# A change to a kernel

A Trainium2 kernel in raw Bass. Each change is traced through the code before it is run; then its result is given, and at the end why.

## The inputs

From the reference program:

~~~python
kernel_name = 'mk_gps_d2_gnn_r16_37ac4c'
~~~

The reference program's inputs, by name, type and shape:

~~~text
x: float32 [3125, 256]
src: int32 [103125]
dst: int32 [103125]
edge_type_8: int32 [103125]
L0_gnn_theta_w: float32 [256, 256]
L0_gnn_theta_b: float32 [256]
L0_gnn_phi_w: float32 [256, 256]
L0_gnn_phi_b: float32 [256]
L0_mix_W_qkv: float32 [256, 768]
L0_mix_b_qkv: float32 [768]
L0_mix_W_out: float32 [256, 256]
L0_mix_b_out: float32 [256]
L0_ffn_Wr: float32 [256, 8]
L0_ffn_br: float32 [8]
L0_ffn_W1: float32 [8, 256, 512]
L0_ffn_b1: float32 [8, 512]
L0_ffn_W2: float32 [8, 512, 256]
L0_ffn_b2: float32 [8, 256]
L0_ffn_gamma: float32 [256]
L0_ffn_beta: float32 [256]
L1_gnn_basis: float32 [4, 256, 256]
L1_gnn_comp: float32 [8, 4]
L1_gnn_loop_w: float32 [256, 256]
L1_gnn_h_bias: float32 [256]
L1_gnn_ln_gamma: float32 [256]
L1_gnn_ln_beta: float32 [256]
L1_mix_W_qkv: float32 [256, 384]
L1_mix_W_out: float32 [128, 256]
L1_mix_b_out: float32 [256]
L1_ffn_gamma: float32 [256]
L1_ffn_beta: float32 [256]
L1_ffn_Wr: float32 [256, 8]
L1_ffn_br: float32 [8]
L1_ffn_W1: float32 [8, 256, 512]
L1_ffn_b1: float32 [8, 512]
L1_ffn_W2: float32 [8, 512, 256]
L1_ffn_b2: float32 [8, 256]
~~~

## The kernel

This version passes the check below. Parts that the changes do not touch are left out, as marked.

~~~python
import concourse.bass as bass
from concourse import mybir
from contextlib import ExitStack
F32 = mybir.dt.float32
I32 = mybir.dt.int32
U32 = mybir.dt.uint32
ALU = mybir.AluOpType
ACT = mybir.ActivationFunctionType
AX = mybir.AxisListType.X
N, D = 3125, 256
NODE_P, NT = 125, 25
GRP = 5
NG = NT // GRP
DK = D // 128
EDGES = 103125
LANES = 128
RING = 16
# ... lines 18 to 20 left out
ROUNDS = STEPS // RING
EMPTY = LANES * STEPS
# ... lines 23 to 29 stand in the diff
LN_EPS = 1e-5
assert NODE_P * NT == N and LANES * STEPS > EDGES and TAIL == RING // 2 and SLOT_BLOCKS % TURN == 0
class Own:
    def __init__(self, eng, sem):
        self.eng, self.sem, self.done = eng, sem, 0
    def step(self, ins):
        ins.then_inc(self.sem, 1)
        self.done = self.done + 1
    def settle(self):
        self.eng.wait_ge(self.sem, self.done)
    def link(self, ins):
        self.step(ins)
        self.settle()
    def loop(self, i, start, per):
        self.base, self.per = self.done, per
        self.done = (i - start) * per + self.base
    def left(self, turns):
        self.done = self.base + turns * self.per
def free(g, u, slots):
    before = slots if u >= slots else GRP - max(w for w in range(GRP) if w % slots == u) + u
# ... lines 50 to 52 left out
def hold(eng, K, sem, value):
    eng.wait_ge(sem, value).then_inc(K.waits_passed, 1)
def variances(nc, K, own, tiles, n, act_asks):
    S, P = K.S[:NODE_P, tiles, :], NODE_P
# ... lines 57 to 64 left out
    P = NODE_P
# ... lines 66 to 71 left out
def setup(nc, K, sem):
# ... lines 73 to 76 left out
    xs_ready, xs_free, xt_psum, xt_free, xt_copied = (sem(n) for n in ("xs_ready", "xs_free", "xt_psum", "xt_free", "xt_copied"))
# ... lines 78 to 80 left out
    P = NODE_P
    PS, A = K.PS, K.arena
# ... lines 83 to 87 left out
    rows = K.G[:, 0:15, :].rearrange("p s d -> p (s d)")[:P, 0:GRP * 768]
    cg = K.arena[:P, 2 * NT * D + STEPS + 256:2 * NT * D + STEPS + 256 + GRP * STEPS].rearrange("p (s k) -> p s k", s=GRP)
    with nc.Block() as block:
        @block.sync
        def _(sp):
            sp.dma_start(dsti, K.in_dst).then_inc(loaded_e, 16)
            for g in range(NG):
                tiles = slice(g * GRP, (g + 1) * GRP)
                sp.dma_start(K.X[:P, tiles, :], K.in_x.rearrange("(p t) d -> p t d", t=NT)[:, tiles, :]).then_inc(loaded_x[g], 16)
# ... lines 97 to 221 left out
        self.base = K.landed_total
# ... lines 223 to 236 left out
def gather_sync(nc, K, sp, L):
    def one(i, steps, first):
        for b in range(steps // HB):
            sp.wait_ge(L.folded, i * RING + HB * (b + 1))
            sp.dma_start(K.hist3[:, bass.ds(i * RING + b * HB, HB), :], K.G[:, b * HB:(b + 1) * HB, :]
                         ).then_inc(L.written[b], 16)
            if steps == RING and b % 2 == 1:
                stage_index(nc, K, sp, L, i + 1, b // 2)
    gather_rounds(sp, one)
def gather_pool(nc, K, pool, L):
    def one(i, steps, first):
        for s in range(steps):
            if s % (RING // 2) == 0:
                hold(pool, K, L.index_staged[s // (RING // 2)], i * 16 + 16)
            if s % HB == 0 and not first:
                hold(pool, K, L.written[s // HB], i * 16)
                hold(pool, K, L.folded, (i - 1) * RING + s + HB + 1)
            if first and s == RING - 1:
                pool.wait_ge(L.folded, 1)
            nc.gpsimd.indirect_dma_start(K.G[:, s, :], None, L.table,
                                         bass.IndirectOffsetOnAxis(ap=K.index_sb[:, s:s + 1], axis=0)
                                         ).then_inc(K.landed[s], 16)
    gather_rounds(pool, one)
def gather_fold(nc, K, v, L, i, steps, first, beside=None):
# ... lines 261 to 274 left out
        last = nc.tensor.transpose(K.PS[:, 0, k * 128:(k + 1) * 128], K.G[:, TAIL - 1, k * 128:(k + 1) * 128], K.ident[:])
# ... lines 276 to 278 left out
        last = nc.tensor.transpose(K.PS[:, 1, k * 128:(k + 1) * 128], K.trail[:, k, 0:LANES], K.ident[:])
# ... lines 280 to 315 left out
def gather0_mix0(nc, K, sem):
# ... lines 317 to 325 left out
    P, PS, A = NODE_P, K.PS, K.arena
    K2 = A[:P, 0:NT * D].rearrange("p (t d) -> p t d", d=D)
    K.dst_part = K2
# ... lines 329 to 335 left out
    wqk = piece(DK * 512).rearrange("p (k n) -> p k n", k=DK)
    wv, wvT, wout = (piece(DK * D).rearrange("p (k n) -> p k n", k=DK) for _ in range(3))
    K.KVW = KVW = piece(DK * D).rearrange("p (k n) -> p k n", k=DK)
    K.wE = wE = piece(DK * 512).rearrange("p (k n) -> p k n", k=DK)
    kvT = piece(DK * D).rearrange("p (k n) -> p k n", k=DK)
    K.trail = piece(DK * (1 + LANES)).rearrange("p (k n) -> p k n", k=DK)
    K.rowE = piece(512)[0:1, :]
# ... lines 343 to 351 left out
    with nc.Block() as block:
# ... lines 353 to 368 left out
        def _(act):
# ... lines 370 to 372 left out
            with act.Fori(0, NG) as g:
                for u in range(GRP):
                    nc.scalar.copy(K.xTs[:, u], K.XT[:, :, bass.ds((g * GRP + u) * P, P)]).then_inc(x_staged, 1)
# ... lines 376 to 393 left out
            with act.Fori(0, NG) as g:
                for u in range(GRP):
                    nc.scalar.copy(K.xTs[:, u], K.XT[:, :, bass.ds((g * GRP + u) * P, P)]).then_inc(x_staged, 1)
# ... lines 397 to 405 left out
            nc.scalar.activation(K.nrm[:, 2:4], K.nrm[:, 0:2], ACT.Sqrt).then_inc(norm_root, 1)
            act.wait_ge(acc_free, NT + GRP)
            act.sem_inc(ae_free, GRP)
            with act.Fori(0, NG) as g:
                for u in range(GRP):
# ... lines 411 to 414 left out
                    nc.scalar.copy(K.xTs[:, u], K.XT[:, :, cols]).then_inc(x_staged, 1)
                    nc.scalar.copy(K.ys[:, u, 0:DK * P].rearrange("p (k n) -> p k n", k=DK), K.Q2T[:, :, cols]).then_inc(q_staged, 1)
                for u in range(GRP):
                    t = g * GRP + u
                    hold(act, K, mix_added, t + 1)
                    nc.scalar.copy(tile_of(K.dst_part, t), PS[:P, u, 0:D]).then_inc(ae_free, 1)
        @block.tensor
        def _(pe):
            pe.wait_ge(centred, 1)
            with pe.Fori(0, NG) as g:
                for u in range(GRP):
                    t = g * GRP + u
                    pe.wait_ge(x_staged, t + 1)
# ... lines 428 to 430 left out
                    nc.tensor.matmul(PS[:P, u, :], K.ones[0:1, 0:P], rowqkv[:, 0:512], start=False, stop=True).then_inc(qk_psum, 1)
                for u in range(GRP):
# ... lines 433 to 435 left out
                    for k in range(DK):
                        last = nc.tensor.transpose(PS[:, 5 + u % 3, k * P:(k + 1) * P], K.xs[:P, u, k * 128:(k + 1) * 128], K.ident[:P, :P])
                    last.then_inc(q2T_psum, 1)
# ... lines 439 to 445 stand in the diff
                    pe.wait_ge(x_staged, t + 1 + NT)
                    pe.wait_ge(v_free, free(g, u, 3))
                    for k in range(DK):
                        nc.tensor.matmul(PS[:P, u % 3, 0:D], K.xTs[:, u, k, :], wv[:, k, :], start=k == 0, stop=False)
                    nc.tensor.matmul(PS[:P, u % 3, 0:D], K.ones[0:1, 0:P], rowqkv[:, 512:768], start=False, stop=True).then_inc(v_psum, 1)
                for u in range(GRP):
                    t = g * GRP + u
                    pe.wait_ge(vk_ready, t + 1)
                    for k in range(DK):
                        nc.tensor.matmul(PS[:, 5, k * D:(k + 1) * D], K.xs[:P, u, k * 128:(k + 1) * 128],
                                         K2[:, bass.ds(t, 1), :].rearrange("p a d -> p (a d)"), start=False, stop=False)
                        last = nc.tensor.matmul(PS[:, 6, k:k + 1], K.ys[:P, u, k * 128:(k + 1) * 128], K.ones[:P, 0:1],
# ... lines 458 to 464 stand in the diff
                    nc.tensor.matmul(PS[:, 3, k * D:(k + 1) * D], wvT[:, d, k * 128:(k + 1) * 128], wout[:, d, :], start=d == 0, stop=d == DK - 1)
# ... lines 466 to 474 left out
            with pe.Fori(0, NG) as g:
                for u in range(GRP):
                    t = g * GRP + u
                    pe.wait_ge(x_staged, t + 1 + 2 * NT)
# ... lines 479 to 481 left out
                    nc.tensor.matmul(PS[:P, u, :], K.ones[0:1, 0:P], K.rowE, start=False, stop=True).then_inc(ae_psum, 1)
# ... lines 483 to 491 left out
        @block.vector
# ... lines 493 to 499 stand in the diff
            v.wait_ge(cnt_back, 16)
# ... lines 501 to 523 left out
            nc.vector.tensor_copy(K.nrm[:, 0:2], PS[:, 6, 0:2]).then_inc(kv_copied, 1)
# ... lines 525 to 536 left out
            with v.Fori(0, NG) as g:
                def constant_part(s):
                    u, X = s // 3, K.X[:P]
                    if s % 3 == 0 and u < GRP:
                        t = g * GRP + u
                        v.wait_ge(ae_psum, t + 1)
                        nc.vector.tensor_tensor(tile_of(X, t), tile_of(X, t), PS[:P, u, D:2 * D], ALU.add).then_inc(mix_added, 1)
                def attention_part(s):
                    u, X = s // 3, K.X[:P]
# ... lines 546 to 570 left out
def tile_of(buf, t):
    return buf[:, bass.ds(t, 1), :].rearrange("p a d -> p (a d)")
def col(buf, t):
    return buf[:NODE_P, bass.ds(t, 1)]
def ends0(nc, K, sem):
    m_used, summed = sem("e0_m_used"), sem("e0_summed")
    P, G, X = NODE_P, K.G, K.X[:NODE_P]
    base = list(K.landed_total)
# ... lines 579 to 623 left out
def add_normed_vector(nc, K, v, own, a, gamma, normed):
    P, X = NODE_P, K.X[:NODE_P]
# ... lines 626 to 638 left out
def experts0(nc, K, sem):
# ... lines 640 to 642 left out
     h_psum, h_ready, y_psum, y_free, asks_a, gives_a, asks_x, gives_x, loaded_next, comp_psum) = (sem("f0_" + n) for n in names)
    P, PS, A, XT = NODE_P, K.PS, K.arena, K.XT
# ... lines 645 to 653 left out
    b2 = [piece(D)[:P] for _ in range(2)]
# ... lines 655 to 669 left out
    K.relW = A[:, ARENA - DK * E8 * D:ARENA].rearrange("p (k n) -> p k n", k=DK)
# ... lines 671 to 674 left out
    K.srcf = srcf = Gf[:, 4 * DK * D:4 * DK * D + IC]
# ... lines 676 to 682 left out
    base = list(K.landed_total)
    CAP = -(-N * 5 // (4 * E8))
    with nc.Block() as block:
# ... lines 686 to 780 left out
        def _(v):
# ... lines 782 to 846 left out
            def experts_sum(g):
# ... lines 848 to 851 left out
                hold(v, K, own.sem, own.done)
# ... lines 853 to 856 left out
                for u in range(GRP):
                    t = g * GRP + u
                    hold(v, K, own.sem, own.done)
                    hold(v, K, y_psum, t + 1)
                    nc.vector.tensor_tensor(tile_of(a, t), tile_of(a, t), PS[:P, 5 + u % 3, 0:D], ALU.add).then_inc(y_free, 1)
# ... lines 862 to 867 left out
            def normed_sum(g):
# ... lines 869 to 873 left out
                hold(v, K, own.sem, own.done)
                own.step(nc.vector.tensor_tensor(a[:, tiles, :], a[:, tiles, :], group_rows(gb[:P, 0:D]), ALU.mult))
                hold(v, K, own.sem, own.done)
                own.step(nc.vector.tensor_tensor(K.X[:P, tiles, :], K.X[:P, tiles, :], a[:, tiles, :], ALU.add))
                hold(v, K, own.sem, own.done)
# ... lines 879 to 893 left out
            normed_sum(NG - 1)
    for s in range(8):
        K.landed_total[s] += 16
def relations(nc, K, sem):
    names = "xs_ready xt_psum xt_free x_staged act_free dve_free act_full index_stored staged_free".split()
    (xs_ready, xt_psum, xt_free, x_staged, act_free, dve_free, act_full, index_stored, staged_free) = (
        sem("r_" + n) for n in names)
    chunk_psum = [sem(f"r_chunk_psum{c}") for c in range(4)]
    stored = [sem(f"r_stored{u}") for u in range(GRP)]
    P, PS, A, XT = NODE_P, K.PS, K.arena, K.XT
    RW = E8 * D
    W = K.relW
    H = A[:P, 0:GRP * RW].rearrange("p (s n) -> p s n", s=GRP)
    assert GRP * RW <= ARENA - DK * RW
    def groups(eng, group):
        group(0, True, False)
        with eng.Fori(1, NG - 1) as g:
            group(g, False, False)
        group(NG - 1, False, True)
# ... lines 913 to 919 stand in the diff
                for u in range(GRP):
                    t = g * GRP + u
                    sp.wait_ge(act_full, t + 1)
                    sp.wait_ge(dve_free, 1 + t)
                    sp.dma_start(K.htab.rearrange("(p t r) d -> p t (r d)", t=NT, r=E8)[:, bass.ds(t, 1), :].rearrange("p a n -> p (a n)"),
                                 H[:, u, :]).then_inc(stored[u], 16)
            for u in range(GRP):
                sp.wait_ge(stored[u], 16 * NG)
            sp.wait_ge(index_stored, 16)
        @block.scalar
        def _(act):
            def staged(t, u):
                hold(act, K, xt_psum, t + 1)
                pt = PS[:, u % 2, 0:DK * P].rearrange("p (k n) -> p k n", k=DK)
                nc.scalar.copy(K.xTs[:, u], pt).then_inc(x_staged, 1)
                nc.scalar.copy(XT[:, :, bass.ds(t * P, P)], pt).then_inc(xt_free, 1)
            def group(g, first, last):
                for u in range(GRP):
                    t = g * GRP + u
                    if not first:
                        act.wait_ge(stored[u], g * 16)
                    for c in range(2):
                        act.wait_ge(chunk_psum[c], t + 1)
                        copied = nc.scalar.copy(H[:, u, c * 512:(c + 1) * 512], PS[:P, 2 + c, :])
                        copied.then_inc(act_free if c == 0 else act_full, 1)
# ... lines 945 to 951 left out
        def _(pe):
            def transposed(t, u, start):
                pe.wait_ge(xs_ready, t + 1)
                if not start:
                    pe.wait_ge(xt_free, t if u == 0 else t - 1)
                for k in range(DK):
                    last_k = nc.tensor.transpose(PS[:, u % 2, k * P:(k + 1) * P], K.xs[:P, u, k * 128:(k + 1) * 128], K.ident[:P, :P])
                last_k.then_inc(xt_psum, 1)
            def group(g, first, last):
                for u in range(GRP):
                    t = g * GRP + u
                    pe.wait_ge(x_staged, t + 1)
                    for c in range(4):
                        if not (first and u == 0):
                            pe.wait_ge((act_free, act_full, staged_free, dve_free)[c], t)
                        for k in range(DK):
                            last_k = nc.tensor.matmul(PS[:P, 2 + c, :], K.xTs[:, u, k, :], W[:, k, c * 512:(c + 1) * 512], start=k == 0, stop=k == DK - 1)
                        last_k.then_inc(chunk_psum[c], 1)
# ... lines 970 to 975 left out
        def _(v):
            def normalised(t, u):
                nc.vector.tensor_scalar(K.xs[:P, u], tile_of(K.X[:P], t), col(K.rstd, t), col(K.nmr, t), ALU.mult, ALU.add).then_inc(xs_ready, 1)
            def group(g, first, last):
                for u in range(GRP):
# ... lines 981 to 984 left out
                    if not first:
                        v.wait_ge(stored[u], g * 16)
                    for c in (2, 3):
                        v.wait_ge(chunk_psum[c], t + 1)
                        nc.vector.tensor_copy(H[:, u, c * 512:(c + 1) * 512], PS[:P, 2 + c, :]).then_inc(staged_free if c == 2 else dve_free, 1)
            for u in range(GRP):
                normalised(u, u)
            groups(v, group)
def gather1_mix1(nc, K, sem):
    L = K.pass1 = Pass(K, sem, "sum", K.htab, K.index1, K.keep, ALU.mult, ALU.add, K.lane_keep, 0.0)
    names = """loaded x_staged kq_psum kq_free v_psum v_free kq_done max_ready exp_ready kT_psum kT_free acc_free ctx_done
               ctx_ready ctxT_psum ctxT_ready w_psum end_weights q_staged ae_psum ae_free mix_added""".split()
    (loaded, x_staged, kq_psum, kq_free, v_psum, v_free, kq_done, max_ready, exp_ready, kT_psum, kT_free, acc_free, ctx_done,
# ... lines 998 to 1000 left out
    P, PS, A, XT = NODE_P, K.PS, K.arena, K.XT
# ... lines 1002 to 1013 left out
    K.trail = piece(DK * (1 + LANES)).rearrange("p (k n) -> p k n", k=DK)
    kmax, ksum, kfac = piece(1), piece(NT), piece(1)
    K.own_part = piece(NT * D)[:P].rearrange("p (t d) -> p t d", d=D)
# ... lines 1017 to 1021 left out
    with nc.Block() as block:
# ... lines 1023 to 1034 left out
        def _(act):
# ... lines 1036 to 1038 left out
            with act.Fori(0, NG) as g:
                for u in range(GRP):
                    nc.scalar.copy(K.xTs[:, u], XT[:, :, bass.ds((g * GRP + u) * P, P)]).then_inc(x_staged, 1)
                for u in range(GRP):
                    t = g * GRP + u
                    hold(act, K, kq_psum, t + 1)
                    nc.scalar.copy(KQ[:, :, bass.ds(t * P, P)], PS[:, u, 0:2 * P].rearrange("p (a n) -> p a n", a=2)).then_inc(kq_free, 1)
                    hold(act, K, v_psum, t + 1)
                    nc.scalar.copy(tile_of(V, t), PS[:P, 5 + u % 3, 0:128]).then_inc(v_free, 1)
            act.wait_ge(max_ready, 1)
            with act.Fori(0, NG) as g:
# ... lines 1050 to 1054 left out
                for u in range(GRP):
# ... lines 1056 to 1058 left out
                    nc.scalar.copy(K.xs[:P, u, 0:128], PS[:P, u % 3, 0:128]).then_inc(kT_free, 1)
            act.sem_inc(ae_free, GRP)
            with act.Fori(0, NG) as g:
                for u in range(GRP):
                    t = g * GRP + u
                    hold(act, K, ae_free, t + 1)
                    nc.scalar.copy(K.xTs[:, u], XT[:, :, bass.ds(t * P, P)]).then_inc(x_staged, 1)
                    nc.scalar.copy(K.ys[:, u, 128:128 + P], KQ[:, 0, bass.ds(t * P, P)]).then_inc(q_staged, 1)
                for u in range(GRP):
                    t = g * GRP + u
                    hold(act, K, mix_added, t + 1)
                    nc.scalar.copy(tile_of(K.own_part, t), PS[:P, u, 0:D]).then_inc(ae_free, 1)
        @block.tensor
        def _(pe):
            pe.wait_ge(loaded, 16 * len(loads))
            with pe.Fori(0, NG) as g:
                for u in range(GRP):
                    t = g * GRP + u
                    pe.wait_ge(x_staged, t + 1)
# ... lines 1078 to 1084 left out
                    for k in range(DK):
                        last = nc.tensor.matmul(PS[:P, 5 + u % 3, 0:128], K.xTs[:, u, k, :], wqkv[:, k, 256:384], start=k == 0, stop=k == DK - 1)
# ... lines 1087 to 1093 stand in the diff
                    pe.wait_ge(exp_ready, t + 1)
                    pe.wait_ge(kT_free, free(g, u, 3))
                    nc.tensor.transpose(PS[:P, u % 3, 0:128], K.ys[:, u, 0:P], K.ident[:]).then_inc(kT_psum, 1)
                for u in range(GRP):
# ... lines 1098 to 1104 stand in the diff
            nc.tensor.matmul(PS[:, 6, 0:D], ctxT, wout, start=True, stop=True).then_inc(w_psum, 1)
            pe.wait_ge(end_weights, 1)
            with pe.Fori(0, NG) as g:
                for u in range(GRP):
# ... lines 1109 to 1111 left out
                    pe.wait_ge(x_staged, t + 1 + NT)
# ... lines 1113 to 1115 left out
                    nc.tensor.matmul(PS[:P, u, D:2 * D], K.ys[:, u, 128:128 + P], Wmix, start=False, stop=True).then_inc(ae_psum, 1)
# ... lines 1117 to 1119 left out
        def _(v):
# ... lines 1121 to 1135 left out
            v.wait_ge(ctx_done, 1)
# ... lines 1137 to 1150 left out
            with v.Fori(0, NG) as g:
                def mix_part(s):
                    u, X = s // 3, K.X[:P]
                    if s % 3 == 0 and u < GRP:
                        t = g * GRP + u
                        v.wait_ge(ae_psum, t + 1)
                        nc.vector.tensor_tensor(tile_of(X, t), tile_of(X, t), PS[:P, u, D:2 * D], ALU.add).then_inc(mix_added, 1)
# ... lines 1158 to 1164 left out
def ends1(nc, K, sem):
    names = "loaded m_used gelu_done asks gives stats_ready normed".split()
    loaded, m_used, gelu_done, asks, gives, stats_ready, normed = (sem("e1_" + n) for n in names)
    P, G, a = NODE_P, K.G, K.own_part
    base = list(K.landed_total)
    gamma = K.wphi[:, 0, :]
    with nc.Block() as block:
        @block.sync
        def _(sp):
            sp.dma_start(gamma, K.ins["gamma_beta1"][:, 0:D].broadcast_to([128, D])).then_inc(loaded, 16)
# ... lines 1175 to 1178 left out
        def _(act):
            with act.Fori(0, NG) as g:
                for u in range(GRP):
                    t = g * GRP + u
                    hold(act, K, m_used, t + 1)
                    nc.scalar.activation(tile_of(a, t), K.xs[:P, u], ACT.Gelu).then_inc(gelu_done, 1)
# ... lines 1185 to 1188 left out
        def _(v):
# ... lines 1190 to 1193 left out
            with v.Fori(0, NG) as g:
                own.loop(g, 0, GRP)
                for u in range(GRP):
# ... lines 1197 to 1199 left out
                    nc.vector.tensor_tensor(K.xs[:P, u], G[:P, u, :], tile_of(a, t), ALU.add).then_inc(m_used, 1)
# ... lines 1201 to 1208 left out
            add_normed_vector(nc, K, v, own, a, gamma, normed)
    ends_taken(K)
# ... lines 1211 to 1222 stand in the diff
        def piece(n):
            at[0] += n
            assert at[0] <= buf.shape[1]
# ... lines 1226 to 1232 left out
    b2 = piece(E8 * D).rearrange("p (e d) -> p e d", e=E8)
# ... lines 1234 to 1242 left out
    before, rowi = piece(128), piece(128).bitcast(I32)
# ... lines 1244 to 1246 left out
    count, base_row, partf = piece(E8)[:P], piece(E8)[:P], piece(1)
    slotf = piece(NT)[:P]
# ... lines 1249 to 1263 stand in the diff
    big = [(W1[:, :, 0:DK * F], ins["ffn1_W1"].rearrange("(e p) n -> p e n", p=128)),
           (W1[:, :, DK * F:W1_WORDS], ins["ffn1_b1"].rearrange("(e p) n -> p e n", p=128)),
# ... lines 1266 to 1270 left out
    def groups(eng, one):
        with eng.Fori(0, NG // 2) as h:
            one(h * 2, K.xs)
            one(h * 2 + 1, K.ys)
# ... lines 1275 to 1284 stand in the diff
        @block.sync
        def _(sp):
            for dst, src in loads:
                sp.dma_start(dst, src).then_inc(loaded, 16)
# ... lines 1289 to 1298 stand in the diff
            sp.wait_ge(out_stored, 16 * NG)
        @block.gpsimd
        def _(pool):
            nc.gpsimd.iota(K.ranki[:P], pattern=[[0, NT], [-1, E8]], base=E8, channel_multiplier=0).then_inc(consts, 1)
            nc.gpsimd.iota(rowi, pattern=[[1, 128]], base=0, channel_multiplier=0).then_inc(consts, 1)
            pool.wait_ge(rows_kept, NG)
# ... lines 1305 to 1346 stand in the diff
                    if first and u == 0:
                        transposed(0, 0)
                    if not (last and u == TURN - 1):
                        transposed(j + 1, u + 1)
                    act.wait_ge(h_psum, j + 1)
                    if not (first and u < 2):
                        act.wait_ge(y_psum, j - 1)
                    for f in range(FK):
                        last_f = nc.scalar.activation(hs[u % 2][:, f * 128:(f + 1) * 128], PS[:, 2 + u % 2, f * 128:(f + 1) * 128], ACT.Gelu,
                                                      bias=w1[u % 2][:, DK * F + f:DK * F + f + 1])
                    last_f.then_inc(h_ready, 1)
            turns(act, one)
        @block.tensor
        def _(pe):
            pe.wait_ge(loaded, 16 * len(loads))
# ... lines 1362 to 1373 stand in the diff
                    pe.wait_ge(xt_free, t + 1 + GRP)
                    pe.wait_ge(lg_free, free(g, u, 3))
                    for k in range(DK):
                        last_k = nc.tensor.matmul(PS[:P, 4 + u % 3, 0:E8], K.xTs[:, u, k, :], wr[:, k, :], start=k == 0, stop=k == DK - 1)
                    last_k.then_inc(lg_psum, 1)
# ... lines 1379 to 1384 left out
            def transposed(i, u):
                s = u % TURN
                pe.wait_ge(rows_in[s], 16 * (i + 1 + u // TURN))
# ... lines 1388 to 1394 stand in the diff
                pe.wait_ge(h_ready, j + 1)
                if not (isinstance(j, int) and j < 2):
                    pe.wait_ge(y_out, j - 1)
# ... lines 1398 to 1400 left out
                last_f.then_inc(y_psum, 1)
            def one(i, first, last):
                if first:
                    transposed(0, 0)
                for u in range(TURN):
                    j = i * TURN + u
                    if not (last and u == TURN - 1):
                        transposed(i, u + 1)
                    pe.wait_ge(rowT_ready, j + 1)
                    pe.wait_ge(w1_ready, j + 1)
                    if not (first and u < 2):
                        pe.wait_ge(h_ready, j - 1)
# ... lines 1413 to 1419 stand in the diff
            turns(pe, one)
            output(SLOT_BLOCKS - 1, SLOT_BLOCKS - 1)
        @block.vector
        def _(v):
            own = K.own_v
            own.eng = v
            link = own.link
            norm_stats(nc, K, v, own, asks, gives)
# ... lines 1428 to 1433 stand in the diff
            link(nc.vector.tensor_scalar(before, rowf, partf, None, ALU.is_gt))
            v.wait_ge(loaded, 16 * len(loads))
            v.sem_inc(lg_free, GRP)
            def logits(g):
# ... lines 1438 to 1444 stand in the diff
                for u in range(GRP):
                    t = g * GRP + u
                    own.step(nc.vector.tensor_scalar(buf[:P, u], tile_of(K.X[:P], t), col(K.rstd, t), col(K.nmr, t), ALU.mult, ALU.add))
# ... lines 1448 to 1464 stand in the diff
            def largest(m, pick):
# ... lines 1466 to 1505 left out
            for k, pick in enumerate((pick1, pick2)):
                link(nc.vector.tensor_tensor(pick, pick, pos, ALU.mult))
                link(nc.vector.tensor_reduce(slotf, pick, AX, ALU.add))
                nc.vector.tensor_copy(slot_i[:, k, :], slotf).then_inc(slots_ready, 1)
                v.wait_ge(slots_ready, k + 1)
            link(nc.vector.tensor_tensor(block_cmp, blocks_upto[0:1].unsqueeze(1).broadcast_to([1, SLOT_BLOCKS, E8]),
                                         rowf[0:1, 0:SLOT_BLOCKS].unsqueeze(2).broadcast_to([1, SLOT_BLOCKS, E8]), ALU.is_le))
# ... lines 1513 to 1518 stand in the diff
                return v.value_load(expert_i[0:1, bass.ds(j, 1)], min_val=0, max_val=E8 - 1)
# ... lines 1520 to 1531 stand in the diff
                    weights(0, 0)
                for u in range(TURN):
                    j = i * TURN + u
                    if not (last and u == TURN - 1):
# ... lines 1536 to 1554 stand in the diff
    with ctx:
        def sb(name, shape, dt=F32):
            return ctx.enter_context(nc.sbuf_tensor(name, shape, dt))
        def sem(name):
            return nc.alloc_semaphore(name)
        def dram(name, shape, dt=F32):
            return nc.dram_tensor(name, shape, dt).ap()
# ... lines 1562 to 1568 stand in the diff
        K.pen = sb("pen", [128, STEPS])
        K.arena = sb("arena", [128, ARENA])
        K.xs = sb("xs", [128, GRP, D])
        K.xTs = sb("xTs", [128, GRP, DK, NODE_P])
        K.S = sb("S", [128, NT, 6])
        K.t1, K.t2, K.t3, K.std, K.rstd, K.nmr = (sb(n, [128, NT]) for n in ("t1", "t2", "t3", "std", "rstd", "nmr"))
# ... lines 1575 to 1583 stand in the diff
        K.out3 = out.rearrange("(p t) d -> p t d", t=NT)
        K.index_sb = sb("index_sb", [128, RING], I32)
        K.nodei, K.lane_i, K.end_i = (sb(n, [128, NT], I32) for n in ("nodei", "lane_i", "end_i"))
        K.goes_on, K.first_i = sb("goes_on", [128, 4]), sb("first_i", [128, 1], I32)
        K.parti = sb("parti", [128, 1], I32)
        K.zero, K.eps = sb("zero", [128, 1]), sb("eps", [128, 1])
        K.ones, K.ident = sb("ones", [128, 128]), sb("ident", [128, 128])
        K.edge_rows = sb("edge_rows_sb", [128, 2, LANES])
        K.lane_keep, K.lane_pen = sb("lane_keep", [128, LANES]), sb("lane_pen", [128, LANES])
        K.wB, K.wphi, K.wtheta = (sb(n, [128, DK, D]) for n in ("wB", "wphi", "wtheta"))
        K.PS = ctx.enter_context(nc.psum_tensor("PS", [128, 8, 512], F32))
        K.pT = lambda u: K.PS[:, u % 4, 0:DK * NODE_P].rearrange("p (k n) -> p k n", k=DK)
        K.pB = lambda u: K.PS[:NODE_P, 4 + u % 3, 0:D]
        K.landed = [sem(f"landed{s}") for s in range(RING)]
        K.landed_total = [16 * GRP if s < GRP else 0 for s in range(RING)]
        K.dve_own, K.waits_passed = sem("dve_own"), sem("waits_passed")
        K.dstf_dram = dram("dstf_dram", [LANES, STEPS])
        K.cnt_dram = dram("cnt_dram", [N + 1])
        K.btab2 = dram("btab", [N, D])
        K.btab = K.btab2.rearrange("(p t) d -> p t d", t=NT)
        wk = lambda name: ins[name].rearrange("(k p) n -> p k n", p=128)
        K.early_loads = [(K.wphi[:], wk("phi_wT")), (K.wtheta[:], wk("theta_wT"))]
        K.hist = dram("hist", [LANES * STEPS + 1, D])
        K.hist3 = K.hist[0:LANES * STEPS, :].rearrange("(p k) d -> p k d", k=STEPS)
        K.in_src = ins["src"]
# ... lines 1609 to 1657 left out
~~~

## The check

Each version is built for the chip and then run in the instruction-level simulator with its race detector on. The run must end, and the outputs must be finite and agree with the reference within bounds. A version can fail by a data race, a semaphore race, a deadlock, NaN or inf, wrong values, a read of memory that it has not written, or a refusal by the build. The simulator fills memory that was never written with NaN and refuses most reads of bytes that still belong to an earlier tile. The race detector takes semaphore waits and drains, with what follows from them, as order. Queue order serves between TensorE's matmuls and transposes, except in the row-tile case below; on another engine it does not order a compute instruction's write after an earlier compute instruction's read, whatever the distance. It also counts as data races, when nothing orders them, two engines on one PSUM bank and 32-partition quadrant, reads included; two matmuls from different row tiles of one tiling mode into one bank and quadrant; and two Pool instructions in which different Q7 cores both read or both write the same 16 partitions, the cores being counted from each operand's start partition. A wait on an engine's compute instruction covers its earlier compute instructions. Most reads of SBUF or PSUM bytes last written under another tensor's name are refused, padding included.

## Change 1, to the kernel above

~~~diff
--- before.py
+++ after.py
@@ -23,7 +23,8 @@
 E8, F = 8, 512
 FK = F // 128
 BLOCK = 128
-TURN = 4
+TURN = 8
+ROW = D + 1
 SLOT_BLOCKS = (2 * N + E8 * (BLOCK - 1)) // BLOCK
 BIG = 1e30
 ARENA = 19968
@@ -439,7 +440,7 @@
             pe.wait_ge(q2T_free, NT + GRP)
             pe.sem_inc(acc_free, GRP)
             for bank in (5, 6):
-                nc.tensor.matmul(PS[:, bank, :], K.zeros[:, 0:128], wqk[:, 0, :], start=True, stop=False)
+                nc.tensor.matmul(PS[:, bank, :], K.empty_row[:, 0:128], wqk[:, 0, :], start=True, stop=False)
             with pe.Fori(0, NG) as g:
                 for u in range(GRP):
                     t = g * GRP + u
@@ -458,7 +459,7 @@
                                                 start=False, stop=False)
                     last.then_inc(acc_free, 1)
             for bank in (5, 6):
-                last = nc.tensor.matmul(PS[:, bank, :], K.zeros[:, 0:128], wqk[:, 0, :], start=False, stop=True)
+                last = nc.tensor.matmul(PS[:, bank, :], K.empty_row[:, 0:128], wqk[:, 0, :], start=False, stop=True)
             last.then_inc(kv_done, 1)
             for k in range(DK):
                 for d in range(DK):
@@ -493,7 +494,9 @@
         def _(v):
             own = K.own_v
             own.eng = v
-            own.link(nc.vector.memset(K.zeros[:], 0.0))
+            own.link(nc.vector.memset(K.empty_row[:], 0.0))
+            own.link(nc.vector.tensor_copy(K.nrm[:, 4:5], K.parti[:]))
+            own.link(nc.vector.tensor_scalar(K.empty_row[:, D:ROW].bitcast(I32), K.nrm[:, 4:5], float(2 * N), None, ALU.add))
             own.link(nc.vector.memset(K.G[:, RING - 1, :], 0.0))
             lane_factors(nc, K, own)
             gather_fold(nc, K, v, L, 0, RING, True)
@@ -913,7 +916,7 @@
     with nc.Block() as block:
         @block.sync
         def _(sp):
-            sp.dma_start(K.slots.rearrange("(j p) d -> p j d", p=BLOCK), K.zeros[:].unsqueeze(1).broadcast_to([BLOCK, SLOT_BLOCKS, D])
+            sp.dma_start(K.slots.rearrange("(j p) d -> p j d", p=BLOCK), K.empty_row[:].unsqueeze(1).broadcast_to([BLOCK, SLOT_BLOCKS, ROW])
                          ).then_inc(K.slots_zeroed, 16)
             sp.dma_start(K.index1, K.srcf.bitcast(I32)).then_inc(index_stored, 16)
             with sp.Fori(0, NG) as g:
@@ -1087,7 +1090,7 @@
                     last.then_inc(v_psum, 1)
             pe.wait_ge(kq_free, NT + GRP)
             pe.sem_inc(acc_free, GRP)
-            nc.tensor.matmul(PS[:, 4, 0:128], K.zeros[:, 0:128], K.ones[:], start=True, stop=False)
+            nc.tensor.matmul(PS[:, 4, 0:128], K.empty_row[:, 0:128], K.ones[:], start=True, stop=False)
             with pe.Fori(0, NG) as g:
                 for u in range(GRP):
                     t = g * GRP + u
@@ -1098,7 +1101,7 @@
                     t = g * GRP + u
                     pe.wait_ge(kT_free, t + 1 + GRP)
                     nc.tensor.matmul(PS[:, 4, 0:128], K.xs[:P, u, 0:128], tile_of(V, t), start=False, stop=False).then_inc(acc_free, 1)
-            nc.tensor.matmul(PS[:, 4, 0:128], K.zeros[:, 0:128], K.ones[:], start=False, stop=True).then_inc(ctx_done, 1)
+            nc.tensor.matmul(PS[:, 4, 0:128], K.empty_row[:, 0:128], K.ones[:], start=False, stop=True).then_inc(ctx_done, 1)
             pe.wait_ge(ctx_ready, 1)
             nc.tensor.transpose(PS[:, 5, 0:128], ctx, K.ident[:]).then_inc(ctxT_psum, 1)
             pe.wait_ge(ctxT_ready, 1)
@@ -1211,12 +1214,13 @@
 def experts1(nc, K, sem):
     names = """loaded loaded_big consts asks gives xs_ready xt_psum xt_free x_staged br_psum lg_psum lg_free rows_kept
                exp_asks exp_gives picks_ready prefix_psum slots_ready rowT_psum rowT_ready w1_ready h_psum h_ready y_psum y_out
-               first_added out_ready out_stored""".split()
+               first_added out_ready out_stored ids_ready""".split()
     (loaded, loaded_big, consts, asks, gives, xs_ready, xt_psum, xt_free, x_staged, br_psum, lg_psum, lg_free, rows_kept,
      exp_asks, exp_gives, picks_ready, prefix_psum, slots_ready, rowT_psum, rowT_ready, w1_ready, h_psum, h_ready, y_psum, y_out,
-     first_added, out_ready, out_stored) = (sem("f1_" + n) for n in names)
+     first_added, out_ready, out_stored, ids_ready) = (sem("f1_" + n) for n in names)
     rows_in = [sem(f"f1_rows_in{u}") for u in range(TURN)]
     stored = [sem(f"f1_stored{u}") for u in range(TURN)]
+    ys_in = [sem(f"f1_ys_in{g}") for g in range(NG)]
     P, PS = NODE_P, K.PS
     def pieces(buf):
         at = [0]
@@ -1249,15 +1253,18 @@
     slot_i = K.ranki[:].rearrange("p t e -> p (t e)")[:P, 0:2 * NT].rearrange("p (k t) -> p k t", k=2)
     expert_f, expert_i = K.lane_pen[0:1, 0:SLOT_BLOCKS], K.edge_rows[0:1, 0, 0:SLOT_BLOCKS].bitcast(I32)
     gamma_beta = K.wphi[:].rearrange("p k n -> p (k n)")
-    rows_node = K.XTraw[:P].rearrange("p (t d) -> p t d", d=D)
-    ys_node = K.XTraw[:P, 0:2 * GRP * D].rearrange("p (s d) -> p s d", d=D)
+    rows_node = K.XTraw[:P].rearrange("p (t d) -> p t d", d=ROW)
+    ids = rows_node[:, :, D].bitcast(I32)
+    rows = [K.XTraw[:, s * ROW:(s + 1) * ROW] for s in range(TURN)]
+    RING_T = 4
+    ys_node = K.arena[:P, 0:2 * NT * D].rearrange("p (k t d) -> p k t d", k=2, d=D)
     G = K.G[:].rearrange("p s d -> p (s d)")
     w1 = [G[:, s * W1_WORDS:(s + 1) * W1_WORDS] for s in range(2)]
     hs = [G[:, 2 * W1_WORDS + s * F:2 * W1_WORDS + (s + 1) * F] for s in range(2)]
-    xT = [K.xTs[:].rearrange("p u k n -> p (u k n)")[:, s * D:(s + 1) * D] for s in range(TURN)]
+    xT = [K.xTs[:].rearrange("p u k n -> p (u k n)")[:, s * D:(s + 1) * D] for s in range(RING_T)]
     m1, m2, mi, ee = K.t1[:P], K.t2[:P], K.t3[:P], K.std[:P]
     scattered = K.landed[RING - 1]
-    scattered_base, base = K.landed_total[RING - 1], list(K.landed_total)
+    scattered_base = K.landed_total[RING - 1]
     ins = K.ins
     loads = [(wr, ins["ffn1_Wr"].rearrange("(k p) e -> p k e", p=128)), (br, ins["ffn1_br"]),
              (gamma_beta, ins["gamma_beta2"].broadcast_to([128, 2 * D]))]
@@ -1275,10 +1282,9 @@
         one(NG - 1, K.xs)
     block_of = lambda table, j: table[bass.ds(j * BLOCK, BLOCK), :]
     TURNS = SLOT_BLOCKS // TURN
-    def turns(eng, one, peeled=1):
-        for i in range(peeled):
-            one(i, i == 0, False)
-        with eng.Fori(peeled, TURNS - 1) as i:
+    def turns(eng, one):
+        one(0, True, False)
+        with eng.Fori(1, TURNS - 1) as i:
             one(i, False, False)
         one(TURNS - 1, False, True)
     with nc.Block() as block:
@@ -1289,10 +1295,19 @@
             for dst, src in big:
                 sp.dma_start(dst, src).then_inc(loaded_big, 16)
             sp.wait_ge(scattered, scattered_base + 16 * 2 * NT)
-            with sp.Fori(0, TURNS) as i:
+            for u in range(TURN):
+                sp.dma_start(rows[u], block_of(K.slots, u)).then_inc(rows_in[u], 16)
+            with sp.Fori(1, TURNS) as i:
                 for u in range(TURN):
-                    sp.wait_ge(xt_psum, NT + GRP - TURN + i * TURN + u + 1)
-                    sp.dma_start(K.xs[:, u, :], block_of(K.slots, i * TURN + u)).then_inc(rows_in[u], 16)
+                    sp.wait_ge(stored[u], i * 16)
+                    sp.dma_start(rows[u], block_of(K.slots, i * TURN + u)).then_inc(rows_in[u], 16)
+            for u in range(TURN):
+                sp.wait_ge(stored[u], 16 * TURNS)
+            for g in range(NG):
+                for k in range(2):
+                    sp.dma_start(ys_node[:, k, g * GRP:(g + 1) * GRP, :],
+                                 K.node_ys[k * N:(k + 1) * N, :].rearrange("(p t) d -> p t d", t=NT)[:, g * GRP:(g + 1) * GRP, :]
+                                 ).then_inc(ys_in[g], 16)
             for g in range(NG):
                 sp.wait_ge(out_ready, GRP * (g + 1))
                 sp.dma_start(K.out3[:, g * GRP:(g + 1) * GRP, :], K.X[:P, g * GRP:(g + 1) * GRP, :]).then_inc(out_stored, 16)
@@ -1305,42 +1320,35 @@
             pool.wait_ge(K.slots_zeroed, 16)
             for k in range(2):
                 pool.wait_ge(slots_ready, k + 1)
+                pool.wait_ge(ids_ready, k + 1)
                 for t in range(NT):
                     nc.gpsimd.indirect_dma_start(K.slots, bass.IndirectOffsetOnAxis(ap=slot_i[:, k, t:t + 1], axis=0),
                                                  rows_node[:, t, :], None).then_inc(scattered, 16)
             with pool.Fori(0, TURNS) as i:
                 for u in range(TURN):
-                    pool.wait_ge(y_out, i * TURN + u + 1)
-                    pool.dma_start(block_of(K.slot_ys, i * TURN + u), K.ys[:, u, :]).then_inc(stored[u], 16)
-            for u in range(TURN):
-                pool.wait_ge(stored[u], 16 * TURNS)
-            for t in range(NT):
-                for k in range(2):
-                    s = 2 * (t % GRP) + k
-                    if t >= GRP:
-                        pool.wait_ge(out_ready if k else first_added, t - GRP + 1)
-                    nc.gpsimd.indirect_dma_start(ys_node[:, s, :], None, K.slot_ys,
-                                                 bass.IndirectOffsetOnAxis(ap=slot_i[:, k, t:t + 1], axis=0)).then_inc(K.landed[s], 16)
+                    hold(pool, K, y_out, i * TURN + u + 1)
+                    nc.gpsimd.indirect_dma_start(K.node_ys, bass.IndirectOffsetOnAxis(ap=rows[u][:, D:ROW].bitcast(I32), axis=0),
+                                                 K.ys[:, u % RING_T, :], None).then_inc(stored[u], 16)
         @block.scalar
         def _(act):
             act.wait_ge(asks, 1)
             nc.scalar.activation(K.std[:P], K.t3[:P], ACT.Sqrt).then_inc(gives, 1)
             act.sem_inc(xt_free, GRP)
-            def front(g, rows):
+            def front(g, buf):
                 for u in range(GRP):
                     t = g * GRP + u
                     act.wait_ge(lg_psum, t + 1)
                     act.wait_ge(xt_psum, t + 1 + GRP)
                     nc.scalar.copy(K.xTs[:, u].rearrange("p k n -> p (k n)"), PS[:, u % 4, 0:DK * P]).then_inc(xt_free, 1)
                 hold(act, K, xs_ready, g + 1)
-                nc.scalar.copy(rows_node[:, bass.ds(g * GRP, GRP), :], rows[:P]).then_inc(rows_kept, 1)
+                nc.scalar.copy(rows_node[:, bass.ds(g * GRP, GRP), 0:D], buf[:P]).then_inc(rows_kept, 1)
             groups(act, front)
             act.wait_ge(exp_asks, 1)
             nc.scalar.activation(ee, m2, ACT.Exp).then_inc(exp_gives, 1)
             act.wait_ge(lg_free, NT + GRP)
             def transposed(j, u):
                 act.wait_ge(xt_psum, NT + GRP + j + 1)
-                nc.scalar.copy(xT[u % TURN], PS[:, u % 2, 0:D]).then_inc(rowT_ready, 1)
+                nc.scalar.copy(xT[u % RING_T], PS[:, u % 2, 0:D]).then_inc(rowT_ready, 1)
             def one(i, first, last):
                 for u in range(TURN):
                     j = i * TURN + u
@@ -1362,12 +1370,12 @@
             nc.tensor.matmul(PS[:, 7, 0:E8], K.ones[0:1, :], br, start=True, stop=True).then_inc(br_psum, 1)
             pe.sem_inc(xt_psum, GRP)
             pe.sem_inc(lg_psum, GRP)
-            def front(g, rows):
+            def front(g, buf):
                 pe.wait_ge(xs_ready, g + 1)
                 for u in range(GRP):
                     pe.wait_ge(xt_free, free(g, u, 4))
                     for k in range(DK):
-                        last_k = nc.tensor.transpose(PS[:, u % 4, k * P:(k + 1) * P], rows[:P, u, k * 128:(k + 1) * 128], K.ident[:P, :P])
+                        last_k = nc.tensor.transpose(PS[:, u % 4, k * P:(k + 1) * P], buf[:P, u, k * 128:(k + 1) * 128], K.ident[:P, :P])
                     last_k.then_inc(xt_psum, 1)
                 for u in range(GRP):
                     t = g * GRP + u
@@ -1388,7 +1396,7 @@
                 if i is not None and not (isinstance(i, int) and i * TURN + u < 2):
                     pe.wait_ge(rowT_ready, i * TURN + u - 1)
                 for k in range(DK):
-                    last_k = nc.tensor.transpose(PS[:, u % 2, k * 128:(k + 1) * 128], K.xs[:, s, k * 128:(k + 1) * 128], K.ident[:])
+                    last_k = nc.tensor.transpose(PS[:, u % 2, k * 128:(k + 1) * 128], rows[s][:, k * 128:(k + 1) * 128], K.ident[:])
                 last_k.then_inc(xt_psum, 1)
             def output(j, u):
                 e = pe.value_load(expert_i[0:1, bass.ds(j, 1)], min_val=0, max_val=E8 - 1)
@@ -1413,7 +1421,7 @@
                     for f in range(FK):
                         for k in range(DK):
                             last_k = nc.tensor.matmul(PS[:, 2 + u % 2, f * 128:(f + 1) * 128], w1[u % 2][:, k * F + f * 128:k * F + (f + 1) * 128],
-                                                      xT[u][:, k * 128:(k + 1) * 128], start=k == 0, stop=k == DK - 1)
+                                                      xT[u % RING_T][:, k * 128:(k + 1) * 128], start=k == 0, stop=k == DK - 1)
                     last_k.then_inc(h_psum, 1)
                     if not (first and u == 0):
                         output(j - 1, u + 1)
@@ -1428,6 +1436,7 @@
             v.wait_ge(br_psum, 1)
             link(nc.vector.tensor_copy(brB, PS[:P, 7, 0:E8]))
             v.wait_ge(consts, 2)
+            nc.vector.tensor_copy(ids, K.nodei[:P]).then_inc(ids_ready, 1)
             link(nc.vector.tensor_copy(rank, K.ranki[:P]))
             link(nc.vector.tensor_copy(rowf, rowi))
             link(nc.vector.tensor_copy(partf, K.parti[:]))
@@ -1438,7 +1447,7 @@
                 for u in range(GRP):
                     hold(v, K, lg_psum, g * GRP + u + 1 + GRP)
                     nc.vector.tensor_tensor(tile_of(lgs, g * GRP + u), PS[:P, 4 + u % 3, 0:E8], brB, ALU.add).then_inc(lg_free, 1)
-            def rows(g, buf, first):
+            def front(g, buf, first):
                 if not first:
                     v.wait_ge(xt_psum, g * GRP)
                     hold(v, K, rows_kept, g - 1)
@@ -1448,17 +1457,17 @@
                 own.settle()
                 own.link(nc.vector.tensor_tensor(buf[:P], buf[:P], spread_group(gamma_beta[:, 0:D]), ALU.mult))
                 nc.vector.tensor_tensor(buf[:P], buf[:P], spread_group(gamma_beta[:, D:2 * D]), ALU.add).then_inc(xs_ready, 1)
-            rows(0, K.xs, True)
-            rows(1, K.ys, True)
+            front(0, K.xs, True)
+            front(1, K.ys, True)
             with v.Fori(1, NG // 2) as h:
                 own.loop(h, 1, 2 * (GRP + 1))
                 logits(h * 2 - 2)
-                rows(h * 2, K.xs, False)
+                front(h * 2, K.xs, False)
                 logits(h * 2 - 1)
-                rows(h * 2 + 1, K.ys, False)
+                front(h * 2 + 1, K.ys, False)
             own.left(NG // 2 - 1)
             logits(NG - 3)
-            rows(NG - 1, K.xs, False)
+            front(NG - 1, K.xs, False)
             logits(NG - 2)
             logits(NG - 1)
             v.wait_ge(lg_free, NT + GRP)
@@ -1513,6 +1522,8 @@
             link(nc.vector.tensor_reduce(expert_f, block_cmp, AX, ALU.add))
             link(nc.vector.tensor_scalar(expert_f, expert_f, float(E8 - 1), None, ALU.min))
             nc.vector.tensor_copy(expert_i, expert_f).then_inc(slots_ready, 1)
+            v.wait_ge(scattered, scattered_base + 16 * NT)
+            nc.vector.tensor_scalar(ids, K.node[:P], float(N), None, ALU.add).then_inc(ids_ready, 1)
             v.wait_ge(slots_ready, 3)
             v.wait_ge(loaded_big, 16 * len(big))
             def expert_of(j):
@@ -1520,12 +1531,14 @@
             def weights(j, u):
                 e = expert_of(j)
                 nc.vector.tensor_copy(w1[u % 2], W1[:, bass.ds(e, 1), :].rearrange("p a n -> p (a n)")).then_inc(w1_ready, 1)
-            def result(j, u):
-                e = expert_of(j)
-                hold(v, K, y_psum, j + 1)
-                if not (isinstance(j, int) and j < TURN):
-                    hold(v, K, stored[u % TURN], (j - u % TURN) * (16 // TURN))
-                nc.vector.tensor_tensor(K.ys[:, u % TURN, :], PS[:, 4 + u % 2, 0:D], b2[:, bass.ds(e, 1), :].rearrange("p a d -> p (a d)"),
+            def result(i, u):
+                e = expert_of(i * TURN + u)
+                hold(v, K, y_psum, i * TURN + u + 1)
+                if u >= RING_T:
+                    hold(v, K, stored[u - RING_T], i * 16 + 16)
+                elif not (isinstance(i, int) and i == 0):
+                    hold(v, K, stored[u + RING_T], i * 16)
+                nc.vector.tensor_tensor(K.ys[:, u % RING_T, :], PS[:, 4 + u % 2, 0:D], b2[:, bass.ds(e, 1), :].rearrange("p a d -> p (a d)"),
                                         ALU.add).then_inc(y_out, 1)
             def one(i, first, last):
                 if first:
@@ -1536,19 +1549,20 @@
                         if not (first and u == 0):
                             hold(v, K, h_ready, j)
                         weights(j + 1, u + 1)
-                    if not (first and u == 0):
-                        result(j - 1, TURN + u - 1)
-            turns(v, one, 2)
-            result(SLOT_BLOCKS - 1, SLOT_BLOCKS - 1)
-            with v.Fori(0, NG) as g:
+                    if u:
+                        result(i, u - 1)
+                    elif not first:
+                        result(i - 1, TURN - 1)
+            turns(v, one)
+            result(TURNS - 1, TURN - 1)
+            for g in range(NG):
+                v.wait_ge(ys_in[g], 32)
                 for k, (weight, done) in enumerate(((m1, first_added), (m2, out_ready))):
-                    for u in range(GRP):
-                        t, s = g * GRP + u, 2 * u + k
-                        X = tile_of(K.X[:P], t)
-                        hold(v, K, K.landed[s], g * 16 + 16 + base[s])
+                    for t in range(g * GRP, (g + 1) * GRP):
                         if k:
-                            hold(v, K, first_added, t + 1)
-                        nc.vector.scalar_tensor_tensor(X, ys_node[:, s, :], weight[:, bass.ds(t, 1)], X, ALU.mult, ALU.add).then_inc(done, 1)
+                            v.wait_ge(first_added, t + 1)
+                        nc.vector.scalar_tensor_tensor(K.X[:P, t, :], ys_node[:, k, t, :], weight[:, t:t + 1], K.X[:P, t, :],
+                                                       ALU.mult, ALU.add).then_inc(done, 1)
 def program(nc, out, ins):
     K = Names()
     ctx = ExitStack()
@@ -1562,7 +1576,7 @@
         K.ins = ins
         K.in_x, K.in_dst = ins["x"], ins["dst"]
         K.X = sb("X", [128, NT, D])
-        K.XTraw = sb("XT", [128, NT * D])
+        K.XTraw = sb("XT", [128, NT * ROW])
         K.XT = K.XTraw[:, 0:DK * N].rearrange("p (k n) -> p k n", k=DK)
         K.G = sb("G", [128, RING, D])
         K.keep = sb("keep", [128, STEPS])
@@ -1575,9 +1589,9 @@
         K.node, K.lane, K.inlane, K.cnt_le, K.cnt_lt = (sb(n, [128, NT]) for n in ("node", "lane", "inlane", "cnt_le", "cnt_lt"))
         K.q2sum, K.k2sum, K.q4sum, K.kscale, K.qscale = (sb(n, [128, NT]) for n in ("q2sum", "k2sum", "q4sum", "kscale", "qscale"))
         K.nrm, K.junk, K.neutral = sb("nrm", [128, 8]), sb("junk", [128, D]), sb("neutral", [1, D])
-        K.zeros, K.ys = sb("zeros", [128, D]), sb("ys", [128, GRP, D])
+        K.empty_row, K.ys = sb("empty_row", [128, ROW]), sb("ys", [128, GRP, D])
         K.ranki = sb("ranki", [128, NT, E8], I32)
-        K.slots, K.slot_ys = dram("slots", [SLOT_BLOCKS * BLOCK, D]), dram("slot_ys", [SLOT_BLOCKS * BLOCK, D])
+        K.slots, K.node_ys = dram("slots", [SLOT_BLOCKS * BLOCK, ROW]), dram("node_ys", [2 * N + BLOCK, D])
         K.slots_zeroed = sem("slots_zeroed")
         K.htab = dram("htab", [N * E8, D])
         K.index1 = dram("index1", [LANES, STEPS + RING - TAIL], I32)
~~~

### Trace

1. The hunks, in order.
- Constants: `TURN` 4 to 8, `ROW = D + 1` = 257.
- gather0/mix1 matmuls: `K.zeros` becomes `K.empty_row[:, 0:128]`, banks 5, 6 and 4.
- gather0 vector: memset of `empty_row`; column 256 gets int32 `2N + partition` through `nrm[:, 4:5]`.
- relations: the slot fill writes 257 words a row.
- experts1 names: `ids_ready`, eight `rows_in`, eight `stored`, five `ys_in`.
- Views: `rows_node` and `ids` in XTraw at stride 257, `rows[0..7]` in XTraw, `ys_node` in the arena, a four-slot `xT`.
- `turns`: one peeled trip.
- Sync: row loads into `rows`, then ten loads of `node_ys`.
- Pool: an `ids_ready` wait, then a scatter of every block into `node_ys`; the per-node gathers go.
- Scalar, tensor: renames, `RING_T`, `rows[s]`.
- Vector: two `ids` writes, the new `result`, an unrolled final sum.
- Allocations: XT 25*257 words, `empty_row`, `slots` 257 wide, `node_ys` of 2N+128 rows.

2. Space and shapes. XT holds 6425 words, and its view needs DK*N = 6250. `rows` needs 8*257 = 2056. `xT` needs 1024 of 1250. `ys_node` needs 2*25*256 = 12800 of 19968 arena words. SBUF growth is about 104 bytes per partition. SLOT_BLOCKS = 7266//128 = 56, which 8 divides, so TURNS = 7. Semaphores grow by 14; the total is not formable from the printed lines.

3. `empty_row`. Is column 256 ordered after the memset, and does any matmul see the integer? Each of the three instructions is an `own.link`, which waits on its own semaphore. The matmuls use columns 0:128 only. The producer of `K.parti` is in left-out lines. The fill gives slot row p of every block the id 6250+p, within 6378 rows.

4. `ids`, first pass. `tensor_copy(ids, K.nodei[:P])` writes column 256, while scalar copies write `0:D`, so the bytes are disjoint. Pool waits `rows_kept` NG, `slots_ready` 1 and `ids_ready` 1. What `nodei` and `node` hold is set in left-out lines.

5. `ids`, second pass. Could the rewrite hit rows still being read? The vector engine waits `scattered` at base + 16*25; the second pass has not started, because Pool waits `ids_ready` 2. Only the full count of all 25 scatters can meet that wait. No cycle forms: the first pass needs nothing later from the vector engine.

6. Row loads. For the first turn sync waits for all 50 scatters, so XTraw's reads as source are over. For turn i it waits `stored[u]` at i*16. That scatter follows `y_out`, which follows `y_psum`, which follows the transpose of `rows[u]`; the old contents are therefore finished with, offsets included. PE waits `rows_in[s]` at `16*(i+1+u//TURN)`; for u = 8, s = 0 and the value is 16*(i+2), the next turn's load.

7. Deadlock? `transposed(i, 8)` needs `stored[0]` of turn i; its output was issued at u = 1. In turn i+1, `transposed(i+1, 7)` at u = 6 needs block (i,7), whose output was issued at u = 0. The chain always points backwards, so it runs.

8. `xT` with four slots. Writing block j+1 follows `xt_psum` of block j+1, issued on PE after the hidden matmuls of j-1. The slot's old reader is block j-3, which is covered. Banks and `w1`/`hs` go by parity, and 8 is even.

9. `result` and `ys`. Slot u%4 was last used by block j-4. For u = 5 it holds on `stored[1]` at i*16+16; for u = 1, i = 2 on `stored[5]` at 32, two turns complete. For `result(i-1, 7)` the value is i*16 on `stored[3]`. All match block j-4. The trip i = 0, u < 4 needs none. Each `stored[u]` has one scatter in flight, since the next one needs a row load that waits on it.

10. Arena reuse. `ys_node` may lie over expert weights. Sync waits every `stored[u]` at 112. These follow all `y_out`, hence all vector reads and, through `y_psum`, all PE reads. The waits close this.

11. Final sum. `ys_in[g]` at 32 needs both loads of a group in full. The second pass waits `first_added` t+1. The store waits `out_ready` 5(g+1). Each of the 6250 node rows has its own slot and is written once, so nothing unwritten is read.

12. The scatter's destinations. Which rows do two blocks share? Padding in every block carries id 6250+p with the same p. One DMA has unique indices, since p differs. Across blocks the same 128 rows recur. Is there an order between two such scatters? Pool issues scatter j after `hold(pool, K, y_out, j+1)`, and never waits for `stored` between scatters. Step 9 shows `result` j waits for scatter j-4 only. So scatters j-3, j-2 and j-1 may be in flight beside j. The Trainium skill's DMA page states that nothing orders DMAs across the engines, and only the full completion count gives order.

13. Do padded blocks fall within three of each other? The 56 blocks hold 7168 slots against 6250 rows, so 918 are padding. Eight partly filled blocks with about 64 empties each take some 512; about 400 remain, three wholly empty blocks at the tail. These are consecutive, and come right after the last expert's partial block. With all 56 in use the mean padding would have to be 114.75 of at most 127 per expert, which is unlikely. Hence, for example, blocks 53, 54 and 55 all write rows 6250 to 6377 unordered: write against write in DRAM.

14. Would this count, given that those rows are never read? Values are unharmed, since sync loads only rows below 2N. But two writes of the same bytes without order are a data race by the check's definition. The 25 scatters of each pass into `K.slots` are also unordered but go to distinct rows. That is consistent with accesses compared by actual row, and also with scatter destinations not being compared at all; this remains open.

15. Weighing. Buffers, ring counts, waits and the final sum close. The one fault found is the shared spill rows of `node_ys`, met near the last blocks on nearly any routing and possibly earlier if an expert has few rows. The forecast is a data race, held with moderate confidence because of step 14. Should the version pass, the riskiest access is the same scatter, and the distance-four `stored` hold would be its only order.

Verdict before the run: it fails with a data race (chance of passing: 42 in 100).

### Result

The version failed with a data race.

~~~text
RaceCondition: Single-core race (core 0)
WRITE(node_ys) without proper synchronization with prior op WRITE(node_ys) that updates f1_stored4 to 112, but this WRITE only waited on f1_stored4 >= 96 since its last clear or decrement (1 increments before that are not counted). Both are SDMA packets (numbered per (queue, engine) ring, over the whole run, in the order their producers registered them): prior is packet #1805 on SWDGE queue 0 (qPoolDynamic) engine 8; current is packet #1806 on SWDGE queue 0 (qPoolDynamic) engine 8: same ring (engine 8), but no packet from #1805 up to (not including) #1806 carries DMB or WB, and a bit on the la [cut]
Prior Instruction I-7740 :  PL DMACopy out=[dt.float32@node_ys_set:[[256, 6378], [1, 256]]] in=[dt.float32@ys_set:[[1280, 128], [1, 256]], dt.int32@XT_set+1284:[[6425, 128], [1, 1]], R[Pool_last_index_7738]] queue=qPoolDynamic mode=Copy oob_is_err=True cce_op=AluOpType.bypass single_packet=False ant_dge_precooked=False  update:S[f1_stored4]+=16
Current Instruction I-7746 :  PL DMACopy out=[dt.float32@node_ys_set:[[256, 6378], [1, 256]]] in=[dt.float32@ys_set+256:[[1280, 128], [1, 256]], dt.int32@XT_set+1541:[[6425, 128], [1, 1]], R[Pool_last_index_7744]] queue=qPoolDynamic mode=Copy oob_is_err=True cce_op=AluOpType.bypass single_packet=False ant_dge_precooked=False  update:S[f1_stored5]+=16
~~~

## Trying a fix

Steps 12 to 14 found it. `f1_stored4` reaching 112 marks the prior as block 52; the current, `f1_stored5`, is block 53, which writes the same padding rows of `node_ys`. Pool must await each scatter's full `stored` count before issuing the next; the message is cut.

~~~diff
--- before.py
+++ after.py
@@ -1330,4 +1330,5 @@
                     nc.gpsimd.indirect_dma_start(K.node_ys, bass.IndirectOffsetOnAxis(ap=rows[u][:, D:ROW].bitcast(I32), axis=0),
                                                  K.ys[:, u % RING_T, :], None).then_inc(stored[u], 16)
+                    pool.wait_ge(stored[u], i * 16 + 16)
         @block.scalar
         def _(act):
~~~

`stored[u]` gains 16 once a turn, so `i * 16 + 16` is exactly the count of the scatter just issued, and every later scatter follows it. That scatter depends on nothing later in Pool's stream, so no cycle forms, and no space or semaphore is added. The remaining risk is a fault behind the stopped run: the arena reuse, the final sum, or the contents of `K.node` and `K.nodei`, which left-out lines set. Chance of passing: 87 in 100.

The patched version passed the check.

The run confirms that the added wait clears the race and that no fault behind it fails the check; the patched version was not run on a chip. It cures the fault but adds more order than needed: every scatter now waits for the previous one, padded or not, so the overlap of up to four is given up. Separate spill rows for any four consecutive blocks, in the fill and in `node_ys`, should keep it.

## Why change 1 failed

The rule that decides the case is the message's, and the Trainium skill's DMA page agrees: two DMAs through one engine that write the same rows are not ordered without a completion wait. A write after an earlier write is not ordered even within one ring.

Before the change Pool stored each block to its own rows of `K.slot_ys`, through `block_of`, so no two stores shared a byte.

On a chip (not run) the output should be unharmed: the printed loads read `node_ys` only below row 2N. Only the checker objects.

The trace in hindsight. The forecast was right. Step 12 decided it: shared spill rows, with only block j-4 ordered.

Step 13 estimated the routing; the reported pair, 52 and 53, fits its picture of a partly filled block followed by wholly empty ones. Step 14 left open whether scatter destinations are compared by row; 52 neighbouring pairs before this one drew no report, so the result points to comparison by actual rows. Step 12 leaned on different engines, while the reported packets share engine 8's ring, which leaves the two writes unordered as well. Steps 3 and 4 rested on left-out lines for `K.parti`, `nodei` and `node`, and step 10 for the arena layout; the patched version's pass bears them out as far as the check reaches.

To carry over. When several DMAs write a shared range, such as dump rows for the padding of indirect scatters, check that those writing the same row are ordered, for example by a completion wait; this check asks for order even if no one reads the row. Compare the distance at which rows recur with the distance that the ring's waits cover.
